# A change to a kernel

A Trainium2 kernel in raw Bass. Each change is traced through the code before it is run; then its result is given, and at the end why.

## The inputs

From the reference program:

~~~python
kernel_name = 'mk_decoder_postln_d1_seqx_r4_370b8a'
~~~

The reference program's inputs, by name, type and shape:

~~~text
x: float32 [2, 512, 1024]
ctx_4096: float32 [2, 1024, 1024]
L0_attn_w_q: float32 [1024, 4096]
L0_attn_w_k: float32 [1024, 1024]
L0_attn_w_v: float32 [1024, 1024]
L0_attn_w_o: float32 [4096, 1024]
L0_attn_w_lq: float32 [1024, 256]
L0_attn_w_lk: float32 [256, 4096]
L0_attn_w_lv: float32 [1024, 4096]
L0_attn_w_lo: float32 [4096, 1024]
L0_xattn_x1_scale: float32 [1]
L0_xattn_x1_zp: float32 [1]
L0_xattn_x2_scale: float32 [1]
L0_xattn_x2_zp: float32 [1]
L0_ffn_weight: float32 [1024, 1024]
~~~

## The kernel

This version passes the check below. Parts that the changes do not touch are left out, as marked.

~~~python
from contextlib import ExitStack
import numpy as np
import concourse.bass as bass
from concourse import mybir
ALU = mybir.AluOpType
ACT = mybir.ActivationFunctionType
F32 = mybir.dt.float32
F32R = mybir.dt.float32r
BF16 = mybir.dt.bfloat16
RMAX = bass.bass_isa.ReduceOp.max
P = 128
B, S, D = 2, 512, 1024
H, KVH, HD = 32, 8, 128
HG = H // KVH
LAT = 256
SC = 1024
FFN = 1024
KT = D // P
TT = S // P
N = 512
EPS = 1e-5
THETA = 10000.0
SCALE = 1.0 / float(np.sqrt(HD))
MASKED = -3.0e38
QMIN, QMAX = 0.0, 255.0
ROUND = 1.5 * 2.0 ** 23
FP8_MAX, ABS_EPS = 448.0, 1e-12
C_LK, C_KV, C_Q, C_LV, C_PREV, C_OWN, CHUNKS = 0, 2, 6, 14, 22, 30, 38
C_LQ = 4
C_TAIL = 8
PER_BATCH = C_LQ + KVH * CHUNKS + C_TAIL
RAW, SPLIT = 4, 6
AHEAD = 4
RAW_SLOT = [c % 4 if c < 32 else (c - 32) % 3 for c in range(CHUNKS)]
SPLIT_SLOT = [c % 6 if c < 18 else (c - 18) % 5 for c in range(CHUNKS)]
LQ_POS, TAIL_POS = 8, 0
FIRST_PARTS = [(0, 1), (2, 3), (4, 5), (6,), (7,), (8,), (), (9,), (), (10,), (), (11,), (12,), (13,), (14,), (15,)]
NEXT_PARTS = [(0, 1), (2, 3), (4, 5), (6,), (7,), (), (), (8,), (9,), (), (10,), (11,), (12,), (13,), (14,), (15,)]
CROSS_PARTS = {1: (0, 0), 2: (0, 1), 4: (1, 0), 5: (1, 1)}
UNITS = 8
ROPES = 2 * HG + 1
TRI = [(3, 0, 0, 512), (2, 1, 512, 384), (0, 1, 896, 128), (1, 2, 1024, 256)]
PT = [(0, 0, 0, 512), (1, 1, 512, 384), (3, 1, 896, 128), (2, 2, 1024, 256)]
SPW = 1280
PT_BANKS = [(0, 0, 512), (1, 512, 512), (2, 1024, 256)]
# ... lines 46 to 62 left out
RAW_BACK, SPLIT_BACK, RAW_USE = distances(RAW_SLOT), distances(SPLIT_SLOT), nth_use()
RAW_PER_GROUP = [RAW_SLOT.count(s) for s in range(RAW)]
def chunk(b, g, c):
    return b * PER_BATCH + C_LQ + g * CHUNKS + c
def program(nc, wstream, xt, x, ctxt, wf, cos, sin, mask, ident, quant, out):
    ctx = ExitStack()
    with ctx:
        def sem(name):
            return ctx.enter_context(nc.semaphore(name))
        r_dram = nc.dram_tensor("r_scratch", (2, P, TT, N), F32, kind="Internal").ap()
        q2_dram = nc.dram_tensor("q2_scratch", (2 * B * KT, P, N), BF16, kind="Internal").ap()
        wf_hi_dram, wf_lo_dram = (nc.dram_tensor(n, (2 * KT, P, N), F32, kind="Internal").ap()
                                  for n in ("wf_hi_scratch", "wf_lo_scratch"))
        NT = B * TT
        def sb(name, shape, dt, stack=ctx):
            return stack.enter_context(nc.sbuf_tensor(name, shape, dt))
# ... lines 79 to 86 left out
        qv = sb("qv", [P, 4], F32)
        sc = sb("sc", [P, 28], F32)
        q1_sums, q1_shift = sb("q1_sums", [P, NT], F32), sb("q1_shift", [P, NT], F32)
        stage = sb("stage", [P, N], F32)
        stage_q = sb("stage_q", [P, N], BF16)
        col_part = sb("col_part", [P, 2, N], F32)
        piece_hi = sb("piece_hi", [P, N], F32R)
        with ExitStack() as mem:
            xT_hi, xT_lo = (sb(n, [P, KT, S], F32R, mem) for n in ("xT_hi", "xT_lo"))
            lq_hi, lq_lo = (sb(n, [P, 2, S], F32R, mem) for n in ("lq_hi", "lq_lo"))
            k_hi, k_lo = (sb(n, [P, S], F32R, mem) for n in ("k_hi", "k_lo"))
            v_hi, v_lo = (sb(n, [P, TT, HD], F32R, mem) for n in ("v_hi", "v_lo"))
            q_hi, q_lo = (sb(n, [P, HG, S], F32R, mem) for n in ("q_hi", "q_lo"))
# ... lines 100 to 107 left out
            q1T = sb("q1T", [P, TT, D], BF16, mem)
# ... lines 109 to 130 left out
        XS, WS, INV, C1, C2, C3, EPS_AT, W_PART, W_RUN, W_ALL, X_PART, X_ALL, NRZ1 = range(12, 25)
        def col(c):
            return sc[:, c:c + 1]
# ... lines 134 to 138 left out
        BANK_A = [ctx.enter_context(nc.psum_tensor(f"bank_a{i}", [P, N], F32)) for i in range(4)]
        BANK_B = [ctx.enter_context(nc.psum_tensor(f"bank_b{i}", [P, N], F32)) for i in range(4)]
# ... lines 141 to 168 left out
        pT_hi_done, pT_lo_done = sem("pT_hi_done"), sem("pT_lo_done")
        o_ready, o_hi_done, o_lo_done = sem("o_ready"), sem("o_hi_done"), sem("o_lo_done")
        part_ready = sem("part_ready")
        added = sem("added")
# ... lines 173 to 175 left out
        stage_in = sem("stage_in")
        affine = sem("affine")
        piece_clipped = sem("piece_clipped")
        q2_done = sem("q2_done")
        q2_out = sem("q2_out")
        piece_turn = sem("piece_turn")
        w_part_done, w_run_done = sem("w_part_done"), sem("w_run_done")
        w_scaled = sem("w_scaled")
        w_clipped, piece_hi_done, piece_lo_done = sem("w_clipped"), sem("piece_hi_done"), sem("piece_lo_done")
        wf_out, wf_hi_in, wf_lo_in = sem("wf_out"), sem("wf_hi_in"), sem("wf_lo_in")
        cols_added = sem("cols_added")
        q2_0_in = [sem(f"q2_0_in{h}") for h in range(2)]
        q2_in, xs_in = sem("q2_in"), sem("xs_in")
# ... lines 189 to 206 left out
        y_done, y_out = sem("y_done"), sem("y_out")
        def wait(eng, s, value):
            if not isinstance(value, int) or value > 0:
                eng.wait_ge(s, value)
# ... lines 211 to 219 left out
        def _(sp):
            def load(b, g, c, pos, n):
# ... lines 222 to 224 left out
                row = chunk(0, g, c)
                sp.dma_start(w_raw[:, slot], wstream[row]).then_inc(raw_in[slot], 16)
            def store_split(m):
                sp.wait_ge(piece_lo_done, m + 1)
                sp.sem_inc(piece_turn, 1)
                sp.dma_start(wf_hi_dram[m], piece_hi[:].bitcast(F32)).then_inc(wf_out, 16)
                sp.dma_start(wf_lo_dram[m], stage[:]).then_inc(wf_out, 16)
            def pieces(b, g, c):
                G = g + KVH * b
                if c == 1:
                    if b == 0:
                        wait(sp, w_part_done, 2 * G)
                    elif isinstance(g, int) and g == 0:
                        sp.wait_ge(w_part_done, 2 * KVH)
                    else:
                        store_split(2 * g - 1)
                        sp.wait_ge(wf_out, 64 * g)
                    sp.sem_inc(piece_turn, 1)
                    sp.dma_start(stage[:], ctxt[2 * G]).then_inc(stage_in, 16)
                if c in (14, 26):
                    j = (14, 26).index(c)
                    sp.wait_ge(q2_done, 2 * G + j + 1)
                    sp.sem_inc(piece_turn, 1)
                    sp.dma_start(q2_dram[2 * G + j], stage_q[:]).then_inc(q2_out, 16)
                    sp.dma_start(stage[:], wf[2 * g] if j else ctxt[2 * G + 1]).then_inc(stage_in, 16)
                if c == 34:
                    if b == 0:
                        sp.wait_ge(w_part_done, 2 * G + 1)
                    else:
                        store_split(2 * g)
                        sp.wait_ge(wf_out, 64 * g + 32)
                    sp.sem_inc(piece_turn, 1)
                    sp.dma_start(stage[:], wf[2 * g + 1]).then_inc(stage_in, 16)
            def load_split(to, of, k, s):
                sp.dma_start(to[:, k].bitcast(F32).rearrange("p (h n) -> p h n", h=2),
                             of[2 * k:2 * k + 2].rearrange("h p n -> p h n")).then_inc(s, 16)
            sp.dma_start(qv[:], quant).then_inc(qv_in, 16)
            for quarter in range(4):
                load_x(sp, 0, quarter)
# ... lines 264 to 315 left out
        def _(pool):
            def low(b, g, c, pos):
                pool.wait_ge(hi_done, chunk(b, g, c) + 1)
                r, s = RAW_SLOT[pos], SPLIT_SLOT[pos]
                nc.gpsimd.tensor_tensor(w_lo[:, s], w_raw[:, r], w_hi[:, s].bitcast(F32),
                                        ALU.subtract).then_inc(lo_done, 1)
            def add_columns(b, G, j):
                pool.wait_ge(q2_done, 2 * G + j + 1)
                pool.wait_ge(cols_added, 2 * G + j + b + 1)
                nc.gpsimd.tensor_tensor(col_part[:, j], col_part[:, j], stage_q[:], ALU.add).then_inc(cols_added, 1)
            def piece_low(m):
                pool.wait_ge(piece_hi_done, m + 1)
                nc.gpsimd.tensor_tensor(stage[:].bitcast(F32R), stage[:], piece_hi[:].bitcast(F32),
                                        ALU.subtract).then_inc(piece_lo_done, 1)
            def add_corr(i, corr):
                pool.wait_ge(sums_added, i + 1)
                pool.wait_ge(corr_done, 2 * (i // TT) + 2)
                nc.gpsimd.tensor_tensor(acc[:, i % TT], acc[:, i % TT], corr[:], ALU.add).then_inc(corr_added, 1)
            def group(b, g, first):
                G = g + KVH * b
                for c in range(CHUNKS):
                    low(b, g, c, c)
                    if c == 12 and first:
                        wait(pool, colsum_ready, 2 * b)
                        nc.gpsimd.memset(col_part[:], 0.0).then_inc(cols_added, 1)
                    if c in (16, 28):
                        add_columns(b, G, (16, 28).index(c))
                    if b and first and C_PREV <= c < C_PREV + TT:
                        add_corr(c - C_PREV, corr0)
                    if b and c in (33, 37):
                        piece_low(2 * g + (33, 37).index(c))
            for b in range(B):
                for c in range(C_LQ):
                    low(b, 0, c - C_LQ, LQ_POS + c)
                group(b, 0, True)
                with pool.Fori(1, KVH) as g:
                    group(b, g, False)
                for c in range(C_TAIL):
                    low(b, KVH, c, TAIL_POS + c)
                if b == 0:
                    pool.wait_ge(w_run_done, 2 * KVH)
                    nc.gpsimd.partition_all_reduce(col(W_ALL), col(W_RUN), P, RMAX).then_inc(w_all, 1)
            for t in range(TT):
                add_corr(TT + t, corr1)
            pool.wait_ge(x_max, 1)
            nc.gpsimd.partition_all_reduce(col(X_ALL), col(X_PART), P, RMAX).then_inc(x_all, 1)
        @block.scalar
        def _(act):
            def high(b, g, c, pos, n):
# ... lines 365 to 367 left out
                if SPLIT_BACK[n[1]]:
                    act.wait_ge(chunk_used, chunk(b, g, c) - SPLIT_BACK[n[1]] + 1)
                nc.scalar.activation(w_hi[:, s], w_raw[:, r], ACT.Copy).then_inc(hi_done, 1)
            def high_ahead(b, g, c, table_g):
                c += AHEAD
# ... lines 373 to 392 left out
            def rotated_high(G, i, hi):
                act.wait_ge(rope_sum, ROPES * G + i + 1)
                nc.scalar.activation(hi, rope_a[i % 2], ACT.Copy).then_inc(rope_hi, 1)
            def exponentials(G, u):
                for i, (_, _, at, w) in enumerate(TRI):
                    act.wait_ge(masked, 4 * (UNITS * G + u) + i + 1)
                    part = probs[:, u % 2, at:at + w]
                    nc.scalar.activation(part, part, ACT.Exp, bias=row_min[:, u % 2, i:i + 1], scale=-1.0,
                                         accum_out=row_sum[:, u % 2, i:i + 1]).then_inc(exped, 1)
            def pT_high(G, u):
                for i, (bank, at, w) in enumerate(PT_BANKS):
                    act.wait_ge(pT_ready, 3 * (UNITS * G + u) + i + 1)
                    nc.scalar.activation(pT_hi[:, at:at + w], BANK_B[bank][:, 0:w], ACT.Copy).then_inc(pT_hi_done, 1)
            def o_high(G, u):
                act.wait_ge(o_ready, UNITS * G + u + 1)
                nc.scalar.activation(o_hi[:, u], BANK_B[3][:], ACT.Copy).then_inc(o_hi_done, 1)
            def root_of_x1(b, t):
                n = TT * b + t
                act.wait_ge(ln_moments, n + 1)
                act.wait_ge(scalars, 1)
                nc.scalar.activation(spread[:, n:n + 1], moments[:, n, 1:2], ACT.Sqrt,
                                     bias=col(EPS_AT)).then_inc(ln_root, 1)
            def shift_piece(G, j):
                act.wait_ge(stage_in, 16 * (4 * G + j + 1))
                act.wait_ge(scalars, 1)
                nc.scalar.activation(stage[:], stage[:], ACT.Identity, bias=qv[:, 3:4],
                                     scale=col(IS2)).then_inc(affine, 1)
            def piece_high(m):
                act.wait_ge(w_clipped, m + 1)
                wait(act, wf_out, 32 * m)
                nc.scalar.activation(piece_hi[:], stage[:], ACT.Copy).then_inc(piece_hi_done, 1)
            def shift_x1(i):
                to = q1f_0 if i < TT else q1f
                act.wait_ge(ln_done, i + 1)
                if i >= TT:
                    act.wait_ge(chunk_used, B * PER_BATCH)
                if i % TT >= 2:
                    act.wait_ge(q1_done, i - 1)
                nc.scalar.activation(to[:, i % 2], acc[:, i % TT], ACT.Relu, bias=qv[:, 1:2],
                                     scale=col(IS1)).then_inc(q1_shifted, 1)
# ... lines 433 to 460 left out
            def store_r(h):
                act.wait_ge(r_stats, TT * (h + 1))
                act.dma_start(r_dram[h], acc[:, :, N * h:N * (h + 1)]).then_inc(r_out, 16)
            def load_acc(h):
                act.wait_ge(r_out, 16 * (h + 1))
                of = x[1].rearrange("p (t n) -> p t n", t=TT)
                act.dma_start(acc[:, :, N * h:N * (h + 1)], of[:, :, N * h:N * (h + 1)]).then_inc(acc_in, 16)
            def crossed(c):
# ... lines 469 to 479 left out
                    centre_q1(c - 14)
                    add_sums(2 * (c - 16))
                    add_sums(2 * (c - 16) + 1)
                if c == C_PREV:
                    for t in range(TT):
                        copy_q1T(t)
                if c in (27, 31):
                    store_r((27, 31).index(c))
                if c in (29, 33):
                    load_acc((29, 33).index(c))
            def group(b, g, tg):
                G = g + KVH * b
                for c in range(CHUNKS):
                    high_ahead(b, g, c, tg)
                    if c == 1 and tg:
                        o_high(G - 1, UNITS - 1)
                    if 2 <= c < 6:
                        rotated_high(G, c - 2, lk_hi[:, c - 2])
                    if c == 6:
                        act.wait_ge(chunk_used, chunk(b, g, C_Q))
                        nc.scalar.activation(v_raw, BANK_B[1][:], ACT.Copy).then_inc(v_copied, 1)
                    if c == 7:
                        rotated_high(G, 4, k_hi[:])
                    if c == 9:
                        act.wait_ge(vT_ready, G + 1)
                        nc.scalar.activation(v_hi[:].rearrange("p t n -> p (t n)"), BANK_B[2][:],
                                             ACT.Copy).then_inc(v_hi_done, 1)
                    if c in (8, 19):
                        shift_piece(G, (8, 19).index(c))
                    if b and not tg and c < C_PREV:
                        crossed(c)
                    if 15 <= c < 19:
                        rotated_high(G, c - 10, q_hi[:, c - 15])
                    if c == C_PREV:
                        for t in range(TT):
                            act.wait_ge(*bank_done(lv_ready, G, t, chunk(b, g, C_PREV)))
                            nc.scalar.activation(lv_hi[:, t], BANK_B[t][:], ACT.Copy).then_inc(lv_hi_done, 1)
                        if b and not tg:
                            crossed(c)
                            act.wait_ge(corr_added, TT)
                        exponentials(G, 0)
                    if c == C_PREV + 1:
                        exponentials(G, 1)
                    if c > C_PREV + 1:
                        u = (c - C_PREV - 2) // 2
                        if c % 2 == 0:
                            pT_high(G, u)
                        else:
                            o_high(G, u)
                            exponentials(G, u + 2) if u + 2 < UNITS else None
                        if b and not tg:
                            crossed(c)
                        if b and c in (29, 35):
                            piece_high(2 * g + (29, 35).index(c))
                pT_high(G, UNITS - 1)
            for b in range(B):
                if b == 0:
                    for quarter in range(4):
                        split_x(0, quarter)
                        high(0, 0, quarter - C_LQ, LQ_POS + quarter, (0, chunk(0, 0, quarter - C_LQ)))
                for c in range(C_LQ):
                    high(b, 0, c, c, (0, chunk(b, 0, c)))
                for l in range(2):
                    act.wait_ge(*((chunk_used, chunk(b, 0, 0)) if l else (lq_ready, b + 1)))
                    nc.scalar.activation(lq_hi[:, l], BANK_A[l][:], ACT.Copy).then_inc(lq_hi_done, 1)
                group(b, 0, 0)
                with act.Fori(1, KVH) as g:
# ... lines 547 to 629 left out
        def _(dve):
# ... lines 631 to 643 left out
            def mask_scores(G, u):
                for i, (_, bank, at, w) in enumerate(TRI):
                    col = at - N * bank
                    dve.wait_ge(scores_ready, 4 * (UNITS * G + u) + (1, 3, 3, 4)[i])
                    dve.sem_inc(scores_seen, 1)
                    nc.vector.tensor_tensor_reduce(
                        out=probs[:, u % 2, at:at + w], in0=BANK_B[bank][:, col:col + w],
                        in1=mask_sb[:, N - w:N], scale=-SCALE, scalar=3.4e38, op0=ALU.add, op1=ALU.min,
                        accum_out=row_min[:, u % 2, i:i + 1]).then_inc(masked, 1)
            def normalise(G, u):
                dve.wait_ge(exped, 4 * (UNITS * G + u + 1))
                nc.vector.reciprocal(row_inv[:, u % 2], row_sum[:, u % 2]).then_inc(inverted, 1)
                dve.wait_ge(inverted, UNITS * G + u + 1)
                for i, (_, _, at, w) in enumerate(TRI):
                    part = probs[:, u % 2, at:at + w]
                    nc.vector.tensor_scalar(part, part, row_inv[:, u % 2, i:i + 1], None,
                                            ALU.mult).then_inc(normed, 1)
            def pT_low(G, u):
                for i, (bank, at, w) in enumerate(PT_BANKS):
                    dve.wait_ge(pT_hi_done, 3 * (UNITS * G + u) + i + 1)
                    nc.vector.tensor_tensor(pT_lo[:, at:at + w], BANK_B[bank][:, 0:w],
                                            pT_hi[:, at:at + w].bitcast(F32), ALU.subtract).then_inc(pT_lo_done, 1)
            def o_low(G, u):
                dve.wait_ge(o_hi_done, UNITS * G + u + 1)
                nc.vector.tensor_tensor(o_lo[:, u], BANK_B[3][:], o_hi[:, u].bitcast(F32),
                                        ALU.subtract).then_inc(o_lo_done, 1)
            def add_part(b, p, half, used, first):
                if first:
                    dve.wait_ge(acc_in, 16 * (b + 1 + (half if b else 0)))
                for t in range(TT):
                    dve.wait_ge(*bank_done(part_ready, p, t, used))
                    if not first:
                        dve.wait_ge(added, 4 * (p - 2) + t + 1)
                    where = acc[:, t, N * half:N * (half + 1)]
                    nc.vector.tensor_tensor(where, BANK_A[t][:], where, ALU.add).then_inc(added, 1)
            def quantise_piece(b, G, j):
                n = 2 * G + j
                dve.wait_ge(affine, n + 1)
                nc.vector.tensor_scalar(stage[:], stage[:], QMIN, QMAX, ALU.max, ALU.min).then_inc(piece_clipped, 1)
                dve.wait_ge(piece_clipped, n + 1)
                wait(dve, q2_out, 16 * n)
                dve.wait_ge(cols_added, n + b + 1)
                nc.vector.tensor_scalar(stage_q[:], stage[:], ROUND, col(RZ2), ALU.add,
                                        ALU.subtract).then_inc(q2_done, 1)
            def largest_weight(G, j):
                m = 2 * G + j
                dve.wait_ge(stage_in, 16 * (4 * G + 3 + j))
                wait(dve, w_run_done, m)
                nc.vector.tensor_reduce(col(W_PART), stage[:], mybir.AxisListType.X, ALU.max,
                                        apply_absolute_value=True).then_inc(w_part_done, 1)
                dve.wait_ge(w_part_done, m + 1)
                nc.vector.tensor_tensor(col(W_RUN), col(W_RUN), col(W_PART), ALU.max).then_inc(w_run_done, 1)
            def clip_weights(g, j):
                m = 2 * g + j
                dve.wait_ge(stage_in, 16 * (4 * (g + KVH) + 3 + j))
                nc.vector.tensor_scalar(stage[:], stage[:], col(WS), FP8_MAX, ALU.mult, ALU.min).then_inc(w_scaled, 1)
                dve.wait_ge(w_scaled, m + 1)
                nc.vector.tensor_scalar(stage[:], stage[:], -FP8_MAX, None, ALU.max).then_inc(w_clipped, 1)
            def round_x1(i):
                at_i = (q1f_0 if i < TT else q1f)[:, i % 2]
                dve.wait_ge(q1_shifted, i + 1)
                nc.vector.tensor_scalar(at_i, at_i, QMAX, ROUND, ALU.min, ALU.add).then_inc(q1_rounded, 1)
            def cross_residual(t, half):
                n = TT * half + t
                dve.wait_ge(cross_ready, n + 1)
                dve.wait_ge(corr_added, t + 1)
                where = acc[:, t, N * half:N * (half + 1)]
                nc.vector.scalar_tensor_tensor(out=where, in0=BANK_A[t][:], scalar=col(S12), in1=where,
                                               op0=ALU.mult, op1=ALU.add).then_inc(cross_summed, 1)
            def half_stats_of_r(t, half):
                dve.wait_ge(cross_summed, TT * half + t + 1)
                nc.vector.bn_stats(stats[:, t, half], acc[:, t, N * half:N * (half + 1)]).then_inc(r_stats, 1)
            def half_stats_of_x1(b, t, half):
                n = TT * b + t
                dve.wait_ge(added, 4 * (4 * KVH * (b + 1) - 2 + half) + t + 1)
                nc.vector.bn_stats(stats[:, n, half], acc[:, t, N * half:N * (half + 1)]).then_inc(ln_stats, 1)
            def moments_of_x1(b, t):
                n = TT * b + t
                half_stats_of_x1(b, t, 1)
                dve.wait_ge(ln_stats, 2 * TT * b + TT + t + 1)
                nc.vector.bn_aggr(moments[:, n], stats[:, n].rearrange("p a n -> p (a n)")).then_inc(ln_moments, 1)
            def layernorm_of_x1(b, t):
                n = TT * b + t
                dve.wait_ge(ln_root, n + 1)
                nc.vector.reciprocal(spread[:, n:n + 1], spread[:, n:n + 1]).then_inc(ln_inv, 1)
                dve.wait_ge(ln_inv, n + 1)
                nc.vector.tensor_scalar(acc[:, t], acc[:, t], moments[:, n, 0:1], spread[:, n:n + 1],
                                        ALU.subtract, ALU.mult).then_inc(ln_done, 1)
            def group(b, g, first):
                G = g + KVH * b
                p = 4 * KVH * b + 4 * g - 2
                tiles = [(BANK_A[h], bank_done(lk_ready, G, h, chunk(b, g, C_KV)), lk_hi[:, h], lk_lo[:, h]) for h in range(HG)]
                tiles += [(BANK_B[0], (kv_ready, G + 1), k_hi[:], k_lo[:])]
                tiles += [(BANK_A[h], bank_done(q_ready, G, h, chunk(b, g, C_LV)), q_hi[:, h], q_lo[:, h]) for h in range(HG)]
                for i in range(ROPES):
# ... lines 739 to 745 left out
                        rotated_low(G, i, hi, lo)
                        dve.wait_ge(v_hi_done, G + 1)
                        nc.vector.tensor_tensor(v_lo[:].rearrange("p t n -> p (t n)"), BANK_B[2][:],
                                                v_hi[:].bitcast(F32).rearrange("p t n -> p (t n)"),
                                                ALU.subtract).then_inc(v_lo_done, 1)
                        quantise_piece(b, G, 0)
                    if i == HG and first and b:
                        for t in range(TT):
                            moments_of_x1(b - 1, t)
                        for t in range(TT):
                            layernorm_of_x1(b - 1, t)
                        round_x1(0)
                        round_x1(1)
# ... lines 759 to 765 left out
                    nc.vector.tensor_tensor(lv_lo[:, t], BANK_B[t][:], lv_hi[:, t].bitcast(F32),
                                            ALU.subtract).then_inc(lv_lo_done, 1)
                mask_scores(G, 0)
                normalise(G, 0)
                mask_scores(G, 1)
                for u in range(UNITS):
                    pT_low(G, u)
                    if u + 1 < UNITS:
                        normalise(G, u + 1)
                    if u in (0, 2) and first and b:
                        for t in range(TT):
                            cross_residual(t, u // 2)
                        for t in range(TT):
                            half_stats_of_r(t, u // 2)
                    if u in (0, 2) and not first:
                        add_part(b, p + u // 2, u // 2, chunk(b, g, C_PREV + 4 + 2 * u), False)
                    if u in (4, 6):
                        add_part(b, p + u // 2, u // 2 - 2, chunk(b, g, C_PREV + 4 + 2 * u), first)
                    if u + 1 < UNITS:
                        o_low(G, u)
                    if u + 2 < UNITS:
                        mask_scores(G, u + 2)
                    if u in (1, 4):
                        if b == 0:
                            largest_weight(G, (1, 4).index(u))
                        else:
                            clip_weights(g, (1, 4).index(u))
            def x_low(b, quarter):
                dve.wait_ge(x_hi_done, 4 * b + quarter + 1)
                k = slice(2 * quarter, 2 * quarter + 2)
                nc.vector.tensor_tensor(xT_lo[:, k].rearrange("p k n -> p (k n)"), x_raw[quarter % 2],
                                        xT_hi[:, k].bitcast(F32).rearrange("p k n -> p (k n)"),
                                        ALU.subtract).then_inc(x_lo_done, 1)
# ... lines 799 to 807 left out
            def correct(b, half):
                corr = corr1 if b else corr0
                dve.wait_ge(colsum_ready, 2 * b + half + 1)
                nc.vector.tensor_scalar(corr[:, N * half:N * (half + 1)], BANK_B[2 + half][:], col(C1), col(C2),
                                        ALU.mult, ALU.add).then_inc(corr_done, 1)
            s1, z1, s2, z2 = (qv[:, c:c + 1] for c in range(4))
            for b in range(B):
# ... lines 815 to 975 left out
        def _(pe):
# ... lines 977 to 985 left out
            def scores(G, u):
                h = 2 * (u // 4) + u % 2
                if u == 0:
                    pe.wait_ge(rope_lo, ROPES * G + ROPES)
                elif u == 1:
                    pe.wait_ge(masked, 4 * (UNITS * G + 1))
                else:
                    pe.wait_ge(pT_lo_done, 3 * (UNITS * G + u - 1))
                for i, (qt, bank, at, w) in enumerate(TRI):
                    q = q_hi[:, h, P * qt:P * qt + P], q_lo[:, h, P * qt:P * qt + P]
                    if u % 4 < 2:
                        k = k_hi[:, 0:w], k_lo[:, 0:w]
                    else:
                        k = lk_hi[:, h, 0:w], lk_lo[:, h, 0:w]
                    col = at - N * bank
                    if u == 0 and i != 2:
                        pe.wait_ge(lv_lo_done, TT * G + bank + 1)
                    product(BANK_B[bank][:, col:col + w], q, k, True, True).then_inc(scores_ready, 1)
# ... lines 1004 to 1017 left out
            def values(G, u):
                h = 2 * (u // 4) + u % 2
                pe.wait_ge(pT_lo_done, 3 * (UNITS * G + u + 1))
                if u == 0:
                    pe.wait_ge(v_lo_done, G + 1)
                    pe.wait_ge(lv_lo_done, TT * G + TT)
                else:
                    pe.wait_ge(o_lo_done, UNITS * G + u)
                for kt, _, at, w in sorted(PT):
                    if u % 4 < 2:
                        v = v_hi[:, kt], v_lo[:, kt]
                    else:
                        v = lv_hi[:, kt, HD * h:HD * (h + 1)], lv_lo[:, kt, HD * h:HD * (h + 1)]
                    p = pT_hi[:, at:at + w], pT_lo[:, at:at + w]
                    last = product(BANK_B[3][:, P * kt:N], v, p, kt == 0, kt == TT - 1)
                last.then_inc(o_ready, 1)
            def split(b, g, c):
                pe.wait_ge(lo_done, chunk(b, g, c) + 1)
            def output(b, g, c, pos, i, p, base, free):
                half, u = i // 4, i % 4
                split(b, g, c)
                for t in range(TT):
                    if u == 0:
                        pe.wait_ge(*(free(t) if half == 0 else (added, 4 * p + t + 1)))
                    o = o_hi[:, base + u, P * t:P * (t + 1)], o_lo[:, base + u, P * t:P * (t + 1)]
                    last = product(BANK_A[t][:], o, weights(pos, 0, N), u == 0, u == 3)
                    if t == TT - 1:
                        last.then_inc(chunk_used, 1)
                    elif u == 3:
                        last.then_inc(part_ready, 1)
# ... lines 1048 to 1055 left out
            def transpose_q1(i):
                pe.wait_ge(q1_done, i + 1)
                bank = BANK_A[i] if i < TT else BANK_B[i % 2]
                of = q1_0[:, i] if i < TT else q1[:, i % 2]
                if i >= TT + 2:
                    pe.wait_ge(q1T_done, i - 1)
                for k in range(KT):
                    last = nc.tensor.transpose(bank[:].bitcast(BF16)[:, P * k:P * (k + 1)],
                                               of[:, P * k:P * (k + 1)], ident_b[:])
                last.then_inc(q1T_ready, 1)
            def early_cross(half, later):
                if not later:
                    pe.wait_ge(q2_0_in[half], 16)
                for k in range(4 * later, 4 * later + 4):
                    for t in range(TT):
                        if k == 0:
                            pe.wait_ge(*((cross_summed, t + 1) if half else (q1T_done, t + 1)))
                        last = nc.tensor.matmul(BANK_A[t][:], q1T[:, t, P * k:P * (k + 1)], q2_0[half][:, k],
                                                start=k == 0, stop=k == KT - 1)
                        if k == KT - 1:
                            last.then_inc(cross_ready, 1)
            def group(b, g, first):
                G = g + KVH * b
# ... lines 1079 to 1125 left out
                for k in range(KT):
                    split(b, g, C_LV + k)
                    for t in range(TT):
                        if k == 0:
                            held = ((rope_read, ROPES * G + HG + 1), (v_copied, G + 1), (v_lo_done, G + 1),
                                    (o_lo_done, UNITS * G))[t]
                            wait(pe, *held)
                        last = product(BANK_B[t][:], xk(k, P * t, P * (t + 1)), weights(C_LV + k, 0, N),
                                       k == 0, k == KT - 1)
# ... lines 1135 to 1138 left out
                def queries_out(t):
                    return rope_read, ROPES * G + HG + 1 + t + 1
                def prev(i):
                    if first:
                        return skip(b, g, C_PREV + i)
                    if i == 0:
                        pe.wait_ge(o_lo_done, UNITS * G)
                    output(b, g, C_PREV + i, C_PREV + i, i, p, 4, queries_out)
                def own(i):
                    if i < 4:
                        pe.wait_ge(o_lo_done, UNITS * G + i + 1)
                    free = queries_out if first else (lambda t: (added, 4 * (p + 1) + t + 1))
                    if first and b:
                        free = lambda t: (cross_summed, TT + t + 1)
                    output(b, g, C_OWN + i, C_OWN + i, i, p + 2, 0, free)
                def part(slot):
                    for i in ((NEXT_PARTS if b else FIRST_PARTS)[slot] if first else (slot,)):
                        prev(i) if i < 8 else own(i - 8)
                    if first and b and slot == 0:
                        for t in range(TT):
                            pe.wait_ge(*queries_out(t))
                            transpose_q1(t)
                    if first and b and slot in CROSS_PARTS:
                        early_cross(*CROSS_PARTS[slot])
                part(0)
                scores(G, 0)
                part(1)
                scores(G, 1)
                for u in range(UNITS):
                    if u < UNITS - 1:
                        part(2 * u + 2)
                    transposes(G, u)
                    if u < UNITS - 1:
                        part(2 * u + 3)
                        values(G, u)
                    if u + 2 < UNITS:
                        scores(G, u + 2)
            for b in range(B):
                for c in range(C_LQ):
                    split(b, 0, c - C_LQ)
                    for k in (2 * c, 2 * c + 1):
                        if k % 2 == 0:
                            pe.wait_ge(x_lo_done, 4 * b + k // 2 + 1)
                        for l in range(2):
                            if k == 0 and b:
                                pe.wait_ge(added, 4 * (4 * KVH * b - 1) + l + 1)
                            at = LAT * (k % 2) + P * l
                            last = product(BANK_A[l][:], weights(LQ_POS + c, at, at + P), xk(k),
# ... lines 1187 to 1191 left out
                if b:
                    pe.wait_ge(added, 4 * 4 * KVH * b)
                    pe.wait_ge(pT_lo_done, 3 * UNITS * KVH * b)
                    pe.wait_ge(tables, 1)
                    column_sums(0)
                group(b, 0, True)
                with pe.Fori(1, KVH) as g:
                    group(b, g, False)
                values(KVH * (b + 1) - 1, UNITS - 1)
                p = 4 * KVH * (b + 1) - 2
                pe.wait_ge(o_lo_done, UNITS * KVH * (b + 1))
                if b + 1 < B:
                    for i in range(C_TAIL):
                        output(b, KVH, i, TAIL_POS + i, i, p, 4, lambda t: (added, 4 * (p - 1) + t + 1))
            def transpose_x2(i):
                pe.wait_ge(x2_done, i + 1)
                for half in range(2):
                    if i >= 2:
                        pe.wait_ge(x2T_lo_done, 2 * (i - 2) + half + 1)
                    for k in range(4):
                        last = nc.tensor.transpose(BANK_B[2 * (i % 2) + half][:, P * k:P * (k + 1)],
                                                   tile(i)[:, P * (4 * half + k):P * (4 * half + k + 1)],
                                                   ident_sb[:])
                    last.then_inc(x2T_ready, 1)
# ... lines 1216 to 1228 left out
            def ffn(i, half):
                pe.wait_ge(x2T_lo_done, 2 * (i + 1))
                if i == 0 and half == 0:
                    pe.wait_ge(wf_hi_in, 16 * KT)
                    pe.wait_ge(wf_lo_in, 16 * KT)
                if i < 2:
                    pe.wait_ge(added, 4 * (4 * KVH * B - 1) + 2 * i + half + 1)
                elif i < TT + 2:
                    pe.wait_ge(ffn_parked, 2 * (i - 2) + half + 1)
                else:
                    pe.wait_ge(ffn_read, 2 * (i - 2 - TT) + half + 1)
                part = slice(N * half, N * (half + 1))
                for k in range(KT):
                    x2 = tuple(x[i // TT][:, i % TT, P * k:P * (k + 1)] for x in (x2T_hi, x2T_lo))
                    last = product(BANK_A[2 * (i % 2) + half][:], x2, (wf_hi[:, k, part], wf_lo[:, k, part]),
                                   k == 0, k == KT - 1)
                last.then_inc(ffn_ready, 1)
            b = B - 1
            for i in range(C_TAIL):
                output(b, KVH, i, TAIL_POS + i, i, p, 4, lambda t: (added, 4 * (p - 1) + t + 1))
                if i == 3:
                    pe.wait_ge(pT_lo_done, 3 * UNITS * KVH * B)
                    transpose_x2(0)
                    transpose_x2(1)
                if i in (5, 6):
                    transpose_x2(i - 3)
            ffn(0, 0)
            ffn(0, 1)
            pe.wait_ge(x2T_lo_done, 2 * TT)
            column_sums(1)
# ... lines 1259 to 1285 left out
_OUT = (B, S, D)
def kernel(x, ctx_4096, L0_attn_w_q, L0_attn_w_k, L0_attn_w_v, L0_attn_w_o, L0_attn_w_lq, L0_attn_w_lk,
# ... lines 1288 to 1318 left out
    def halves(w):
        return np.asarray(w).reshape(-1, P, 2, N).transpose(0, 2, 1, 3).reshape(-1, P, N)
    arrays = {
        "wstream": np.stack(chunks), "xt": xt, "x": xr,
        "ctx": halves(ctx_4096), "wf": halves(L0_ffn_weight),
        "cos": cos, "sin": sin, "mask": mask, "ident": np.eye(P, dtype=np.float32), "quant": quant,
    }
    nc = bacc.Bacc("TRN2", target_bir_lowering=False, num_devices=1, dynamic_dma_scratch_size=1024)
    args = {}
    for name, a in arrays.items():
        arrays[name] = np.ascontiguousarray(a)
        args[name] = nc.dram_tensor(name, a.shape, mybir.dt.from_np(a.dtype), kind="ExternalInput").ap()
    out = nc.dram_tensor("out", (B, TT, P, D), F32, kind="ExternalOutput").ap()
    program(nc, args["wstream"], args["xt"], args["x"], args["ctx"], args["wf"], args["cos"], args["sin"],
# ... lines 1333 to 1336 left out
~~~

## The check

Each version is built for the chip and then run in the instruction-level simulator with its race detector on. The run must end, and the outputs must be finite and agree with the reference within bounds. A version can fail by a data race, a semaphore race, a deadlock, NaN or inf, wrong values, a read of memory that it has not written, or a refusal by the build. The simulator fills memory that was never written with NaN and refuses most reads of bytes that still belong to an earlier tile.

## Change 1, to the kernel above

~~~diff
--- before.py
+++ after.py
@@ -35,8 +35,8 @@
 SPLIT_SLOT = [c % 6 if c < 18 else (c - 18) % 5 for c in range(CHUNKS)]
 LQ_POS, TAIL_POS = 8, 0
 FIRST_PARTS = [(0, 1), (2, 3), (4, 5), (6,), (7,), (8,), (), (9,), (), (10,), (), (11,), (12,), (13,), (14,), (15,)]
-NEXT_PARTS = [(0, 1), (2, 3), (4, 5), (6,), (7,), (), (), (8,), (9,), (), (10,), (11,), (12,), (13,), (14,), (15,)]
-CROSS_PARTS = {1: (0, 0), 2: (0, 1), 4: (1, 0), 5: (1, 1)}
+NEXT_PARTS = [(0,), (1,), (2, 3), (4,), (5, 6), (7, 8), (), (9,), (), (10,), (), (11,), (12,), (13,), (14,), (15,)]
+CROSS_PARTS = {1: (0, 0), 2: (0, 1), 3: (1, 0), 4: (1, 1)}
 UNITS = 8
 ROPES = 2 * HG + 1
 TRI = [(3, 0, 0, 512), (2, 1, 512, 384), (0, 1, 896, 128), (1, 2, 1024, 256)]
@@ -90,7 +90,7 @@
         stage = sb("stage", [P, N], F32)
         stage_q = sb("stage_q", [P, N], BF16)
         col_part = sb("col_part", [P, 2, N], F32)
-        piece_hi = sb("piece_hi", [P, N], F32R)
+        stage_w, piece_hi = sb("stage_w", [P, N], F32), sb("piece_hi", [P, N], F32R)
         with ExitStack() as mem:
             xT_hi, xT_lo = (sb(n, [P, KT, S], F32R, mem) for n in ("xT_hi", "xT_lo"))
             lq_hi, lq_lo = (sb(n, [P, 2, S], F32R, mem) for n in ("lq_hi", "lq_lo"))
@@ -179,6 +179,7 @@
         q2_done = sem("q2_done")
         q2_out = sem("q2_out")
         piece_turn = sem("piece_turn")
+        wf_in = sem("wf_in")
         w_part_done, w_run_done = sem("w_part_done"), sem("w_run_done")
         w_scaled = sem("w_scaled")
         w_clipped, piece_hi_done, piece_lo_done = sem("w_clipped"), sem("piece_hi_done"), sem("piece_lo_done")
@@ -228,33 +229,38 @@
                 sp.wait_ge(piece_lo_done, m + 1)
                 sp.sem_inc(piece_turn, 1)
                 sp.dma_start(wf_hi_dram[m], piece_hi[:].bitcast(F32)).then_inc(wf_out, 16)
-                sp.dma_start(wf_lo_dram[m], stage[:]).then_inc(wf_out, 16)
+                sp.dma_start(wf_lo_dram[m], stage_w[:]).then_inc(wf_out, 16)
+            def load_wf(b, g, j):
+                G = g + KVH * b
+                if b == 0:
+                    wait(sp, w_part_done, 2 * G + j)
+                elif j or not isinstance(g, int) or g:
+                    sp.wait_ge(wf_out, 64 * g + 32 * j)
+                else:
+                    sp.wait_ge(w_part_done, 2 * KVH)
+                sp.sem_inc(piece_turn, 1)
+                sp.dma_start(stage_w[:], wf[2 * g + j]).then_inc(wf_in, 16)
             def pieces(b, g, c):
                 G = g + KVH * b
+                if c == 0 and b and not (isinstance(g, int) and g == 0):
+                    store_split(2 * g - 1)
                 if c == 1:
-                    if b == 0:
-                        wait(sp, w_part_done, 2 * G)
-                    elif isinstance(g, int) and g == 0:
-                        sp.wait_ge(w_part_done, 2 * KVH)
-                    else:
-                        store_split(2 * g - 1)
-                        sp.wait_ge(wf_out, 64 * g)
+                    wait(sp, q2_done, 2 * G)
                     sp.sem_inc(piece_turn, 1)
                     sp.dma_start(stage[:], ctxt[2 * G]).then_inc(stage_in, 16)
-                if c in (14, 26):
-                    j = (14, 26).index(c)
+                if c == 4:
+                    load_wf(b, g, 0)
+                if c in (14, 30):
+                    j = (14, 30).index(c)
                     sp.wait_ge(q2_done, 2 * G + j + 1)
                     sp.sem_inc(piece_turn, 1)
                     sp.dma_start(q2_dram[2 * G + j], stage_q[:]).then_inc(q2_out, 16)
-                    sp.dma_start(stage[:], wf[2 * g] if j else ctxt[2 * G + 1]).then_inc(stage_in, 16)
-                if c == 34:
-                    if b == 0:
-                        sp.wait_ge(w_part_done, 2 * G + 1)
-                    else:
-                        store_split(2 * g)
-                        sp.wait_ge(wf_out, 64 * g + 32)
-                    sp.sem_inc(piece_turn, 1)
-                    sp.dma_start(stage[:], wf[2 * g + 1]).then_inc(stage_in, 16)
+                    if j == 0:
+                        sp.dma_start(stage[:], ctxt[2 * G + 1]).then_inc(stage_in, 16)
+                if c == 22 and b:
+                    store_split(2 * g)
+                if c == 25:
+                    load_wf(b, g, 1)
             def load_split(to, of, k, s):
                 sp.dma_start(to[:, k].bitcast(F32).rearrange("p (h n) -> p h n", h=2),
                              of[2 * k:2 * k + 2].rearrange("h p n -> p h n")).then_inc(s, 16)
@@ -325,7 +331,7 @@
                 nc.gpsimd.tensor_tensor(col_part[:, j], col_part[:, j], stage_q[:], ALU.add).then_inc(cols_added, 1)
             def piece_low(m):
                 pool.wait_ge(piece_hi_done, m + 1)
-                nc.gpsimd.tensor_tensor(stage[:].bitcast(F32R), stage[:], piece_hi[:].bitcast(F32),
+                nc.gpsimd.tensor_tensor(stage_w[:].bitcast(F32R), stage_w[:], piece_hi[:].bitcast(F32),
                                         ALU.subtract).then_inc(piece_lo_done, 1)
             def add_corr(i, corr):
                 pool.wait_ge(sums_added, i + 1)
@@ -342,8 +348,8 @@
                         add_columns(b, G, (16, 28).index(c))
                     if b and first and C_PREV <= c < C_PREV + TT:
                         add_corr(c - C_PREV, corr0)
-                    if b and c in (33, 37):
-                        piece_low(2 * g + (33, 37).index(c))
+                    if b and c in (17, 33):
+                        piece_low(2 * g + (17, 33).index(c))
             for b in range(B):
                 for c in range(C_LQ):
                     low(b, 0, c - C_LQ, LQ_POS + c)
@@ -413,14 +419,14 @@
                 nc.scalar.activation(spread[:, n:n + 1], moments[:, n, 1:2], ACT.Sqrt,
                                      bias=col(EPS_AT)).then_inc(ln_root, 1)
             def shift_piece(G, j):
-                act.wait_ge(stage_in, 16 * (4 * G + j + 1))
+                act.wait_ge(stage_in, 16 * (2 * G + j + 1))
                 act.wait_ge(scalars, 1)
                 nc.scalar.activation(stage[:], stage[:], ACT.Identity, bias=qv[:, 3:4],
                                      scale=col(IS2)).then_inc(affine, 1)
             def piece_high(m):
                 act.wait_ge(w_clipped, m + 1)
                 wait(act, wf_out, 32 * m)
-                nc.scalar.activation(piece_hi[:], stage[:], ACT.Copy).then_inc(piece_hi_done, 1)
+                nc.scalar.activation(piece_hi[:], stage_w[:], ACT.Copy).then_inc(piece_hi_done, 1)
             def shift_x1(i):
                 to = q1f_0 if i < TT else q1f
                 act.wait_ge(ln_done, i + 1)
@@ -483,10 +489,10 @@
                 if c == C_PREV:
                     for t in range(TT):
                         copy_q1T(t)
-                if c in (27, 31):
-                    store_r((27, 31).index(c))
-                if c in (29, 33):
-                    load_acc((29, 33).index(c))
+                if c in (28, 30):
+                    load_acc((28, 30).index(c))
+                if c in (26, 28):
+                    store_r((26, 28).index(c))
             def group(b, g, tg):
                 G = g + KVH * b
                 for c in range(CHUNKS):
@@ -529,8 +535,8 @@
                             exponentials(G, u + 2) if u + 2 < UNITS else None
                         if b and not tg:
                             crossed(c)
-                        if b and c in (29, 35):
-                            piece_high(2 * g + (29, 35).index(c))
+                    if b and c in (12, 29):
+                        piece_high(2 * g + (12, 29).index(c))
                 pT_high(G, UNITS - 1)
             for b in range(B):
                 if b == 0:
@@ -687,18 +693,18 @@
                                         ALU.subtract).then_inc(q2_done, 1)
             def largest_weight(G, j):
                 m = 2 * G + j
-                dve.wait_ge(stage_in, 16 * (4 * G + 3 + j))
+                dve.wait_ge(wf_in, 16 * (m + 1))
                 wait(dve, w_run_done, m)
-                nc.vector.tensor_reduce(col(W_PART), stage[:], mybir.AxisListType.X, ALU.max,
+                nc.vector.tensor_reduce(col(W_PART), stage_w[:], mybir.AxisListType.X, ALU.max,
                                         apply_absolute_value=True).then_inc(w_part_done, 1)
                 dve.wait_ge(w_part_done, m + 1)
                 nc.vector.tensor_tensor(col(W_RUN), col(W_RUN), col(W_PART), ALU.max).then_inc(w_run_done, 1)
             def clip_weights(g, j):
                 m = 2 * g + j
-                dve.wait_ge(stage_in, 16 * (4 * (g + KVH) + 3 + j))
-                nc.vector.tensor_scalar(stage[:], stage[:], col(WS), FP8_MAX, ALU.mult, ALU.min).then_inc(w_scaled, 1)
+                dve.wait_ge(wf_in, 16 * (2 * KVH + m + 1))
+                nc.vector.tensor_scalar(stage_w[:], stage_w[:], col(WS), FP8_MAX, ALU.mult, ALU.min).then_inc(w_scaled, 1)
                 dve.wait_ge(w_scaled, m + 1)
-                nc.vector.tensor_scalar(stage[:], stage[:], -FP8_MAX, None, ALU.max).then_inc(w_clipped, 1)
+                nc.vector.tensor_scalar(stage_w[:], stage_w[:], -FP8_MAX, None, ALU.max).then_inc(w_clipped, 1)
             def round_x1(i):
                 at_i = (q1f_0 if i < TT else q1f)[:, i % 2]
                 dve.wait_ge(q1_shifted, i + 1)
@@ -729,6 +735,11 @@
                 dve.wait_ge(ln_inv, n + 1)
                 nc.vector.tensor_scalar(acc[:, t], acc[:, t], moments[:, n, 0:1], spread[:, n:n + 1],
                                         ALU.subtract, ALU.mult).then_inc(ln_done, 1)
+            def weight_piece(b, g, j):
+                if b == 0:
+                    largest_weight(g, j)
+                else:
+                    clip_weights(g, j)
             def group(b, g, first):
                 G = g + KVH * b
                 p = 4 * KVH * b + 4 * g - 2
@@ -749,6 +760,7 @@
                                                 v_hi[:].bitcast(F32).rearrange("p t n -> p (t n)"),
                                                 ALU.subtract).then_inc(v_lo_done, 1)
                         quantise_piece(b, G, 0)
+                        weight_piece(b, g, 0)
                     if i == HG and first and b:
                         for t in range(TT):
                             moments_of_x1(b - 1, t)
@@ -769,14 +781,12 @@
                 normalise(G, 0)
                 mask_scores(G, 1)
                 for u in range(UNITS):
+                    if u < 2 and first and b:
+                        for t in range(TT):
+                            cross_residual(t, u)
                     pT_low(G, u)
                     if u + 1 < UNITS:
                         normalise(G, u + 1)
-                    if u in (0, 2) and first and b:
-                        for t in range(TT):
-                            cross_residual(t, u // 2)
-                        for t in range(TT):
-                            half_stats_of_r(t, u // 2)
                     if u in (0, 2) and not first:
                         add_part(b, p + u // 2, u // 2, chunk(b, g, C_PREV + 4 + 2 * u), False)
                     if u in (4, 6):
@@ -785,11 +795,11 @@
                         o_low(G, u)
                     if u + 2 < UNITS:
                         mask_scores(G, u + 2)
-                    if u in (1, 4):
-                        if b == 0:
-                            largest_weight(G, (1, 4).index(u))
-                        else:
-                            clip_weights(g, (1, 4).index(u))
+                    if u < 2 and first and b:
+                        for t in range(TT):
+                            half_stats_of_r(t, u)
+                    if u == 1:
+                        weight_piece(b, g, 1)
             def x_low(b, quarter):
                 dve.wait_ge(x_hi_done, 4 * b + quarter + 1)
                 k = slice(2 * quarter, 2 * quarter + 2)
@@ -1152,14 +1162,14 @@
                         free = lambda t: (cross_summed, TT + t + 1)
                     output(b, g, C_OWN + i, C_OWN + i, i, p + 2, 0, free)
                 def part(slot):
-                    for i in ((NEXT_PARTS if b else FIRST_PARTS)[slot] if first else (slot,)):
-                        prev(i) if i < 8 else own(i - 8)
                     if first and b and slot == 0:
                         for t in range(TT):
                             pe.wait_ge(*queries_out(t))
                             transpose_q1(t)
                     if first and b and slot in CROSS_PARTS:
                         early_cross(*CROSS_PARTS[slot])
+                    for i in ((NEXT_PARTS if b else FIRST_PARTS)[slot] if first else (slot,)):
+                        prev(i) if i < 8 else own(i - 8)
                 part(0)
                 scores(G, 0)
                 part(1)
@@ -1173,6 +1183,9 @@
                         values(G, u)
                     if u + 2 < UNITS:
                         scores(G, u + 2)
+            def last_output(b, i):
+                p = 4 * KVH * (b + 1) - 2
+                output(b, KVH, i, TAIL_POS + i, i, p, 4, lambda t: (added, 4 * (p - 1) + t + 1))
             for b in range(B):
                 for c in range(C_LQ):
                     split(b, 0, c - C_LQ)
@@ -1197,12 +1210,15 @@
                 group(b, 0, True)
                 with pe.Fori(1, KVH) as g:
                     group(b, g, False)
-                values(KVH * (b + 1) - 1, UNITS - 1)
-                p = 4 * KVH * (b + 1) - 2
-                pe.wait_ge(o_lo_done, UNITS * KVH * (b + 1))
+                for i in range(C_TAIL // 2):
+                    if i == 2:
+                        values(KVH * (b + 1) - 1, UNITS - 1)
+                    if i in (0, 3):
+                        pe.wait_ge(o_lo_done, UNITS * KVH * (b + 1) - (0 if i else 1))
+                    last_output(b, i)
                 if b + 1 < B:
-                    for i in range(C_TAIL):
-                        output(b, KVH, i, TAIL_POS + i, i, p, 4, lambda t: (added, 4 * (p - 1) + t + 1))
+                    for i in range(C_TAIL // 2, C_TAIL):
+                        last_output(b, i)
             def transpose_x2(i):
                 pe.wait_ge(x2_done, i + 1)
                 for half in range(2):
@@ -1244,12 +1260,11 @@
                                    k == 0, k == KT - 1)
                 last.then_inc(ffn_ready, 1)
             b = B - 1
-            for i in range(C_TAIL):
-                output(b, KVH, i, TAIL_POS + i, i, p, 4, lambda t: (added, 4 * (p - 1) + t + 1))
-                if i == 3:
-                    pe.wait_ge(pT_lo_done, 3 * UNITS * KVH * B)
-                    transpose_x2(0)
-                    transpose_x2(1)
+            pe.wait_ge(pT_lo_done, 3 * UNITS * KVH * B)
+            transpose_x2(0)
+            transpose_x2(1)
+            for i in range(C_TAIL // 2, C_TAIL):
+                last_output(b, i)
                 if i in (5, 6):
                     transpose_x2(i - 3)
             ffn(0, 0)
@@ -1323,7 +1338,7 @@
         "ctx": halves(ctx_4096), "wf": halves(L0_ffn_weight),
         "cos": cos, "sin": sin, "mask": mask, "ident": np.eye(P, dtype=np.float32), "quant": quant,
     }
-    nc = bacc.Bacc("TRN2", target_bir_lowering=False, num_devices=1, dynamic_dma_scratch_size=1024)
+    nc = bacc.Bacc("TRN2", target_bir_lowering=False, num_devices=1, dynamic_dma_scratch_size=512)
     args = {}
     for name, a in arrays.items():
         arrays[name] = np.ascontiguousarray(a)
~~~

### Trace

1. Diff, hunk by hunk.
- `NEXT_PARTS`/`CROSS_PARTS`: the PE slots for dummy, own and cross chunks of b=1, g=0.
- `stage_w`, `wf_in`: a new 2 KiB buffer per partition and its semaphore.
- SP `store_split`, `load_wf`, `pieces`: weight pieces leave `stage`; waits on `w_part_done`, `wf_out`, `q2_done`; loads at c=4 and 25, stores at c=0 and 22.
- Pool: `piece_low` on `stage_w`, at c=17 and 33.
- Act: `shift_piece` counts 2G; `piece_high` at c=12 and 29; `load_acc` moves from c=29, 33 to 28, 30, and `store_r` from c=27, 31 to 26, 28.
- DVE: `largest_weight`/`clip_weights` wait on `wf_in`; `weight_piece` after `quantise_piece(G, 0)` and at u=1; `cross_residual`/`half_stats_of_r` at u=0, 1.
- PE: cross work before the chunks in `part`; tail outputs split around `values`.
- DMA scratch 1024 to 512.

2. Is `stage` safely reused? The c=1 load waits `q2_done` 2G, and the c=14 load waits 2G+1; `quantise_piece` is the last reader of each piece. G=0 gives counts 16 and 32; G=1 gives 48 and 64; G=15 gives 496 and 512. `shift_piece` waits `16 * (2 * G + j + 1)`, the same numbers. One load is in flight at a time, so this closes.

3. Is `stage_w` written before each read, and drained before each reload? For b=0, `load_wf` waits `w_part_done` 2G+j, the previous reduce. For b=1, g=0, j=0 it waits 16. Piece m=0 is then clipped, copied to `piece_hi`, subtracted by Pool, and stored at c=22 after `piece_lo_done` 1. The j=1 load waits `wf_out` 32, the total of both stores. For g=1, c=0 stores m=1 and c=4 waits 64. For g=7 the waits are 448 and 480. `wf_in` for b=1 is `16 * (2 * KVH + m + 1)`, first 272, after sixteen earlier loads. `piece_high(m)` waits `wf_out` 32m, which protects `piece_hi`. All operands are SBUF, so Pool may take them. The final store of m=15 is in lines left out, and the function it would use now names `stage_w`.

4. Can these new waits deadlock? SP c=22 needs Pool c=17, whose chunk 17 is raised by Act at c=13, and `piece_high` at Act c=12, which needs the DVE clip after `quantise_piece(G, 0)`. That clip needs the SP load at c=4. Every edge points to an earlier position. The second clip at DVE u=1 needs SP c=25, whose new wait needs that store. Act c=29 follows `o_high(G, 2)`, which requires pT_low(2), issued by DVE after the u=1 clip. No cycle appears. Where `WS` is written relative to the earlier first clip lies in left-out lines; no judgement is made.

5. Do the new PE slots starve the split ring? Act at c raises chunk c+4; from chunk 23 on, the ring distance is five, so it needs chunk c-1 used. At c=24 it needs 23, used in slot 1. At c=27 it needs 26, slot 3. At c=28 it needs 27, slot 4, before `transposes(G, 1)`. At c=30 it needs 29, slot 5, before `values(G, 1)`; Act reaches c=30 after `o_high(G, 2)`. Slot 4 itself reads chunk 28, raised at c=24; slot 5 reads 30, raised at c=26 before `pT_high(G, 1)`. The ring keeps moving. The list has sixteen entries and covers 0 to 15 once each.

6. Are the crossed products ordered? Slot 2 completes half 0 and increments `cross_ready` to 4; DVE runs `cross_residual(t, 0)` before `pT_low(G, 0)`. Slot 3 waits `cross_summed` t+1 before reusing `BANK_A[t]`. Slot 4 completes half 1, DVE consumes it at u=1, and slot 5's own(0) waits `(cross_summed, TT + t + 1)`. `q2_0_in[1]` is now awaited at slot 3; its load is not visible.

7. Are the residual stores and loads in order on Act? At c=26 `store_r(0)` waits `r_stats` 4, which DVE gives at the end of u=0. At c=28 the load branch stands first: `load_acc(0)` waits `r_out` 16 with only store 0 issued, then `store_r(1)` is issued after `r_stats` 8. At c=30 `load_acc(1)` waits `r_out` 32. The `r_out` counts are therefore unambiguous: the first wait precedes the second store in the issuing stream.

8. Does the same hold for `acc_in`? Both loads end with `.then_inc(acc_in, 16)`. The reader is `dve.wait_ge(acc_in, 16 * (b + 1 + (half if b else 0)))`: 32 for half 0 at DVE u=4, 48 for half 1 at u=6. One earlier load per b=0 accounts for 16. So the value 32 must mean load 0 alone has landed.
Before the change, load 1 was issued at Act c=33, after `exponentials(G, 6)`. That waits for `masked` of u=6, produced by `mask_scores(G, u + 2)` at the end of DVE u=4, behind `add_part` and its wait for 32. The wait had passed before load 1 existed.
Now c=30 has u=(30-24)//2=3: Act runs `pT_high(G, 3)` and then `crossed(30)`. That needs only `transposes(G, 3)`, behind DVE `normalise(G, 3)` at u=2. DVE need not have reached u=4.

9. Does anything else make load 0 finish before load 1 starts? `load_acc(1)` waits only `r_out` 32. `store_r(1)` follows load 0 in issue order but waits only `r_stats`. No printed line on Act waits for `acc_in` between c=28 and c=30. The Trainium skill's DMA page states that completion is not FIFO per issuing engine, and that two DMAs in flight sharing one semaphore let early increments of the second fill the first's count. The wait for 32 can be met by part of load 0 and part of load 1, and `add_part` would then read `acc` half 0 before it has landed.

10. Is the tail legal? Outputs i=0 to 2 use `o_hi[:, 4 + i]` after `o_lo_done` less one; i=3 uses index 7 and waits the full count, after `values` at i=2. Banks A serve outputs and `BANK_B[3]` serves `values`. This closes. Total space cannot be formed from the printed lines.

11. Weighing: the stage split, the ring and the cross ordering close. The `acc_in` wait for 32 has lost the order that kept load 1 out of flight; it is an ambiguous wait on the permitted schedules, ahead of any resulting stale read. The forecast is a semaphore race on `acc_in`.

Verdict before the run: it fails with a semaphore race (chance of passing: 17 in 100).

### Result

The version passed the check. It also gave the right result on a Trainium2 chip.

## Why change 1 passed

A near version was refused by the build:

~~~text
AssertionError: ran out of SBUF while allocating tensor q1T (dt.bfloat16[128, 4, 1024]); need 8192B, have 7936B (base=221408, top=229344)
  line 1347, in kernel: program(nc, args["wstream"], args["xt"], args["x"], args["ctx"], args["wf"], args["cos"], args["sin"],
  line 108, in program: q1T = sb("q1T", [P, TT, D], BF16, mem)
  line 78, in sb: return stack.enter_context(nc.sbuf_tensor(name, shape, dt))
~~~

From that version to this one:

~~~diff
--- before.py
+++ after.py
@@ -490,8 +490,8 @@
                     for t in range(TT):
                         copy_q1T(t)
-                if c in (27, 31):
-                    store_r((27, 31).index(c))
-                if c in (29, 33):
-                    load_acc((29, 33).index(c))
+                if c in (28, 30):
+                    load_acc((28, 30).index(c))
+                if c in (26, 28):
+                    store_r((26, 28).index(c))
             def group(b, g, tg):
                 G = g + KVH * b
@@ -796,7 +796,7 @@
                     if u + 2 < UNITS:
                         mask_scores(G, u + 2)
-                    if u in (2, 3) and first and b:
+                    if u < 2 and first and b:
                         for t in range(TT):
-                            half_stats_of_r(t, u - 2)
+                            half_stats_of_r(t, u)
                     if u == 1:
                         weight_piece(b, g, 1)
@@ -1339,5 +1339,5 @@
         "cos": cos, "sin": sin, "mask": mask, "ident": np.eye(P, dtype=np.float32), "quant": quant,
     }
-    nc = bacc.Bacc("TRN2", target_bir_lowering=False, num_devices=1, dynamic_dma_scratch_size=1024)
+    nc = bacc.Bacc("TRN2", target_bir_lowering=False, num_devices=1, dynamic_dma_scratch_size=512)
     args = {}
     for name, a in arrays.items():
~~~

Space is where it nearly broke. The near version already has `stage_w`: 512 F32 values, 2048 bytes per partition. Its message shows `q1T` needing 8192 bytes between 221408 and 229344, which leaves 7936, so it is 256 short. Of the differing lines only `dynamic_dma_scratch_size=512` bears on space. Read as bytes per partition (likely; the message does not give the unit), it returns 512, for 8448 available and 256 to spare. The kernel before the change, without `stage_w` and with 1024, had 9984 there. The deciding rule is the allocator's bound, from the message.

The other risk is `acc_in`, raised by both loads, with a reader waiting for 32. The closing lines are the branch order at c=28, `load_acc` then `store_r`, and `act.wait_ge(r_out, 16 * (h + 1))`. Load 0 is issued before store 1 on Act, and load 1 waits for `r_out` 32, which needs all of store 1. The Trainium skill's DMA page says a semaphore increment is strongly ordered after every earlier write from that SDMA engine. All these transfers have 128 partitions outermost, so each uses 16 engines. Hence load 0's data and its increments land before load 1 is issued. How the checker models this is not printed. The near version stopped at build, so its crossed timing was not run.

The trace in hindsight. Step 9 went wrong in its conclusion, that the wait for 32 can be met by part of load 0 and part of load 1. The waits it listed are as the code has them: "`load_acc(1)` waits only `r_out` 32. `store_r(1)` follows load 0 in issue order but waits only `r_stats`." It looked only for a direct wait on `acc_in` and treated the store's completion as saying nothing of load 0. The same DMA page's strong-ordering rule, with 16 engines for each transfer, makes that completion cover load 0. The page's warning of a later k = 1 DMA does not fit these shapes. Step 8 was right that DVE need not have reached u=4 and that the old protection through `exponentials(G, 6)` was gone, but step 11 took the lost order for an absent one. The supposed second fault, a stale read of `acc`, falls with it.

Step 10 dropped space with "Total space cannot be formed". The total could not, but the printed change could: 2048 bytes added for `stage_w`, with the scratch argument halved beside it, a sign that space was tight.

To carry over. When two DMAs sharing a semaphore are brought closer together, check whether the second waits on a full completion of a DMA issued between them on the same queue and the same 16 engines, since its strongly ordered increments cover the first. When a buffer is added together with a smaller scratch size, weigh the two in bytes.
